# A change to a kernel

A Trainium2 kernel in raw Bass. Each change is traced through the code before it is run; then its result is given, and at the end why.

## The inputs

From the reference program:

~~~python
kernel_name = 'mk_decoder_postln_d2_seqx_r4_19e76b'
~~~

The reference program's inputs, by name, type and shape:

~~~text
x: float32 [4, 512, 512]
fside_BxS2xS2_0: float32 [4, 512, 512]
ctx_1024: float32 [4, 512, 256]
L0_attn_in_proj_w: float32 [2048, 512]
L0_attn_conv_w: float32 [1024, 4]
L0_attn_conv_b: float32 [1024]
L0_attn_x_proj_w: float32 [160, 1024]
L0_attn_dt_proj_w: float32 [1024, 128]
L0_attn_dt_proj_b: float32 [1024]
L0_attn_A_log: float32 [1024, 16]
L0_attn_D: float32 [1024]
L0_attn_out_proj_w: float32 [512, 1024]
L0_ffn_w_gate: float32 [2048, 512]
L0_ffn_w_up: float32 [2048, 512]
L0_ffn_w_down: float32 [512, 2048]
L1_attn_mu_x: float32 [512]
L1_attn_Wx1: float32 [512, 160]
L1_attn_Wx2: float32 [5, 32, 512]
L1_attn_Wr: float32 [512, 256]
L1_attn_Ww1: float32 [512, 64]
L1_attn_Ww2: float32 [64, 256]
L1_attn_bw: float32 [256]
L1_attn_Wk: float32 [512, 256]
L1_attn_Wv: float32 [512, 512]
L1_attn_Wg: float32 [512, 512]
L1_attn_bonus: float32 [32, 8]
L1_attn_gn_w: float32 [16]
L1_attn_gn_b: float32 [16]
L1_attn_Wo: float32 [512, 512]
L1_xattn_in_proj_w: float32 [512, 256]
L1_xattn_conv_w: float32 [512, 1, 4]
L1_xattn_conv_b: float32 [512]
L1_xattn_x_proj_w: float32 [48, 512]
L1_xattn_dt_proj_w: float32 [512, 16]
L1_xattn_dt_proj_b: float32 [512]
L1_xattn_A_log: float32 [512, 16]
L1_xattn_D: float32 [512]
L1_ffn_Wr: float32 [512, 8]
L1_ffn_Wg: float32 [8, 512, 352]
L1_ffn_Wu: float32 [8, 512, 352]
L1_ffn_Wd: float32 [8, 352, 512]
L1_ffn_Sg: float32 [512, 1408]
L1_ffn_Su: float32 [512, 1408]
L1_ffn_Sd: float32 [1408, 512]
L1_ffn_Wsg: float32 [512, 1]
~~~

## The kernel

This version passes the check below. Parts that the changes do not touch are left out, as marked.

~~~python
from contextlib import ExitStack, contextmanager
from itertools import zip_longest
import concourse.bass as bass
from concourse import mybir
F32 = mybir.dt.float32
BF16 = mybir.dt.bfloat16
ALU = mybir.AluOpType
ACT = mybir.ActivationFunctionType
AX = mybir.AxisListType
P = 128
T = 512
HT = T // 2
# ... lines 13 to 59 left out
        slot, at = down_place(tiles, p)
# ... lines 61 to 99 left out
        self.at = {slot: n for n, slot in enumerate(order)}
# ... lines 101 to 124 left out
class WeightSplitter:
    SEMAPHORES = [f"landed{i}" for i in range(SPLIT_RING)] + [f"stored{i}" for i in range(SPLIT_RING)] + ["high", "low_dve", "low_pool", "low_act", "rest"]
    def __init__(self, source, split, whole, parts, slots, pool_share, banks=None):
        self.source, self.split, self.whole, self.parts, self.slots = source, split, whole, parts, slots
# ... lines 129 to 131 left out
    def begin(self, sems):
        self.landed, self.stored = sems[0:SPLIT_RING], sems[SPLIT_RING:2 * SPLIT_RING]
        self.high_done, self.low_dve, self.low_pool, self.low_act, self.rest = sems[2 * SPLIT_RING:]
# ... lines 135 to 145 left out
    def rest_part(self, pe, n, ident, minus):
        before = sum(self.by_pe(i) for i in range(n))
# ... lines 148 to 150 left out
        for c in range(-(-self.columns[n] // T)):
            at = slice(c * T, min((c + 1) * T, self.columns[n]))
            bank = self.banks[:, c, 0:at.stop - at.start]
            pe.matmul(bank, ident, self.whole[n % SPLIT_RING][:, at], start=True, stop=False)
            mm = pe.matmul(bank, minus, self.parts[n % SPLIT_RING][:, 0, at], start=False, stop=True)
        mm.then_inc(self.rest, 1)
    def take_rest(self, act, n):
        act.wait_ge(self.rest, sum(self.by_pe(i) for i in range(n + 1)))
        at = slice(0, self.columns[n])
        act.activation(self.parts[n % SPLIT_RING][:, 1, at], self.banks.rearrange("p c t -> p (c t)")[:, at], ACT.Copy).then_inc(self.low_act, 1)
    def move(self, sp, between=None):
        count = len(self.slots)
        for n in range(count + 3):
# ... lines 164 to 170 left out
            if n >= 3:
                self.wait_low(sp, n - 3)
                at = slice(0, self.columns[n - 3])
                sp.dma_start(self.split[self.slots[n - 3]][:, :, at],
                             self.parts[(n - 3) % SPLIT_RING][:, :, at]).then_inc(self.stored[(n - 3) % SPLIT_RING], 16)
        for i in range(SPLIT_RING):
            sp.wait_ge(self.stored[i], 16 * len(range(i, count, SPLIT_RING)))
    def high_part(self, act, n):
# ... lines 179 to 181 left out
        at = slice(0, self.columns[n])
        act.activation(self.parts[n % SPLIT_RING][:, 0, at], self.whole[n % SPLIT_RING][:, at], ACT.Copy).then_inc(self.high_done, 1)
    def low_part(self, engine, n):
        engine.wait_ge(self.high_done, n + 1)
        at = slice(0, self.columns[n])
        engine.tensor_tensor(self.parts[n % SPLIT_RING][:, 1, at], self.whole[n % SPLIT_RING][:, at], self.parts[n % SPLIT_RING][:, 0, at],
# ... lines 188 to 190 left out
def high(x):
    flat = x.bitcast(BF16)
    if len(x.shape) == 3:
        return flat.rearrange("p k (t two) -> p k t two", two=2)[:, :, :, 1]
    return flat.rearrange("p (t two) -> p t two", two=2)[:, :, 1]
def low(engine, out, x):
    return engine.tensor_tensor(out, x, high(x), ALU.subtract)
def halves(region):
    return region.bitcast(BF16)
def product(k, pe, out, w, at, m, x_hi, x_lo, start, stop, rows=P, tell=False):
    rows = rows if isinstance(rows, slice) else slice(0, rows)
    w_hi, w_lo = w[rows, 0, at:at + m], w[rows, 1, at:at + m]
# ... lines 203 to 207 left out
def keep_busy(k, pe, bank, count):
    for _ in range(count):
        pe.matmul(k.ps[:, bank, :], k.identb, k.identb[:, None, :].broadcast_to([P, 4, P]), start=True, stop=True)
def stream_block(k, sp, slots_end, last=NSLOTS):
    k.w.load_until(sp, slots_end, RING - 1, last)
class ScanInputs:
    def __init__(self, k, which, source, banks, slots, dt_banks=None, row_banks=None, ready=False):
# ... lines 215 to 222 left out
        self.ts, self.ts_lo = k.bc[0:self.TR, 7168:7168 + T], halves(k.hh[0][0:self.TR, 0:T // 2])
# ... lines 224 to 248 left out
    def take_low(self, act):
        act.wait_ge(self.ts_mm, 1)
        act.activation(self.ts, self.bank(0)[0:self.TR, :], ACT.Copy).then_inc(self.ts_in, 1)
        act.wait_ge(self.bcs_mm, 1)
        act.activation(self.k.scan_rows, self.bank(1), ACT.Copy).then_inc(self.bcs_in, 1)
# ... lines 254 to 262 left out
    def act_row(self, act, r):
        act.wait_ge(self.row_mm, r + 1)
        act.activation(self.row(r), self.row_bank(r), ACT.Copy, scale=16.0).then_inc(self.row_in, 1)
# ... lines 266 to 274 left out
    def split_low(self, dve):
        dve.wait_ge(self.ts_in, 1)
        low(dve, self.ts_lo, self.ts).then_inc(self.tsplit, 1)
# ... lines 278 to 291 left out
    def build_spread(self, pool):
        k = self.k
        pool.tensor_copy(k.spread.rearrange("p (s c) -> p s c", c=32),
                         k.pick[:, :, None].broadcast_to([P, 2 * GRP, 32])).then_inc(self.spread, 1)
    def split_x(self, pool, j):
        pool.wait_ge(self.xs, j + 1)
        low(pool, self.ylo[:, j, :], self.y[:, j, :]).then_inc(self.ysplit, 1)
    def weights(self, pe, name):
        return self.k.w.wait(pe, self.slots[name])
    def low_product(self, pe, c):
        k, width = self.k, self.TR + P
        if c < 6:
            wt, n = self.weights(pe, "low"), c
# ... lines 305 to 307 left out
        for out, at, m, done in ((self.bank(0)[0:self.TR, :], n * width, self.TR, self.ts_mm),
                                 (self.bank(1), n * width + self.TR, P, self.bcs_mm)):
            mm = product(k, pe, out, wt, at, m, high(self.y[:, c, :]), self.ylo[:, c, :], c == 0, c == self.J - 1, tell=(at == n * width))
# ... lines 311 to 314 left out
    def dt_product(self, pe, j):
        k = self.k
        wt = self.weights(pe, "dt")
        at = 0 if self.which == 0 else 2 * KM * P
# ... lines 319 to 324 left out
        product(k, pe, self.dt_bank(j), wt, at + j * P, P, high(self.ts), self.ts_lo, True, True, rows=self.TR,
# ... lines 326 to 341 left out
        at = P * (r // GRP)
        pe.matmul(self.row_bank(r), self.k.spread[q, at:at + P], self.k.scan_rows[q, :], start=True, stop=True).then_inc(self.row_mm, 1)
def first_preparation(nc, k, slot, last, splitter):
    with ExitStack() as ctx:
# ... lines 346 to 349 left out
        s = ScanInputs(k, 0, lambda j: k.projected[:, j, :], (4, 5), {"low": W_PREP0, "dt": W_PREP0 + 1})
# ... lines 351 to 359 left out
        def _(pe):
            for j in range(J0):
# ... lines 362 to 364 left out
                for c in range(KM):
                    if j == 0:
                        pe.wait_ge(xsplit, c + 1)
                    mm = product(k, pe, k.ps[:, j % 4, :], wt, ((j % 3) * KM + c) * P, P, high(k.first_x[:, c, :]),
# ... lines 369 to 379 left out
        def _(act):
            for j in range(J0):
                act.wait_ge(proj, j + 1)
                act.activation(k.projected[:, j, :], k.ps[:, j % 4, :], ACT.Copy).then_inc(copied, 1)
# ... lines 384 to 409 left out
        def _(dve):
            for c in range(KM):
                low(dve, k.first_x_lo[:, c, :], k.first_x[:, c, :]).then_inc(xsplit, 1)
# ... lines 413 to 421 left out
def second_preparation(nc, k, slot, last, sources, store=None):
    with ExitStack() as ctx:
        def sem(name):
            return k.sem(f"second_{name}")
        xsplit, proj, copied, gproj, gated, gsplit, mgate, msplit = [
            sem(n) for n in ("xsplit", "proj", "copied", "gproj", "gated", "gsplit", "mgate", "msplit")]
        ctx_in, res_in, weights_in, stored = [sem(n) for n in ("ctx_in", "res_in", "weights_in", "stored")]
        here = store is None
        s = ScanInputs(k, 1, lambda j: k.bc[:, j * T:(j + 1) * T], (4, 5), {"low": W_PREP1 + 2})
# ... lines 431 to 435 left out
        ym_lo = halves(k.held[:, 0:4, :].rearrange("p j t -> p (j t)")).rearrange("p (j t) -> p j t", t=T)
        rlo = halves(k.held[:, 4:6, :].rearrange("p j t -> p (j t)")).rearrange("p (j t) -> p j t", t=T)
# ... lines 438 to 458 left out
        def _(pe):
            def project(j):
# ... lines 461 to 463 left out
                for c in range(KI1):
                    if j == 0:
                        pe.wait_ge(xsplit, c + 1)
                    mm = product(k, pe, k.ps[:, 4 + j % 2, :], wt, (j * KI1 + c) * P, P, high(k.ctxT[:, c, :]), xlo[:, c, :],
                                 c == 0, c == KI1 - 1, tell=(c == 0))
                mm.then_inc(proj, 1)
            def gate(j):
                wt = k.w.wait(pe, W_PROJ + 3 + j // 3)
                if j >= 2:
                    pe.wait_ge(gated, j - 1)
                for c in range(KM):
                    if j == 0:
                        pe.wait_ge(gsplit, c + 1)
                    mm = product(k, pe, gate_bank(j), wt, ((j % 3) * KM + c) * P, P, high(residual[:, c, :]), rlo[:, c, :],
# ... lines 478 to 481 left out
            def mix(j):
                wt = k.w.wait(pe, mixer_slots[j // 3])
                pe.wait_ge(msplit, j + 1)
                for m in range(KM):
                    product(k, pe, k.ps[:, m, :], wt, ((j % 3) * KM + m) * P, P, high(k.y0[:, j, :]), ym_lo[:, j, :],
# ... lines 487 to 527 left out
        def _(act):
            def copy_x(j):
                act.wait_ge(proj, j + 1)
                act.activation(s.source(j), k.ps[:, 4 + j % 2, :], ACT.Copy).then_inc(copied, 1)
            def gate_silu(j):
                act.wait_ge(gproj, j + 1)
                act.activation(gates_in[:, j, :], gate_bank(j), ACT.Silu).then_inc(gated, 1)
# ... lines 535 to 561 left out
        def _(pool):
            def mixer_low(j):
                pool.wait_ge(mgate, j + 1)
                low(pool, ym_lo[:, j, :], k.y0[:, j, :]).then_inc(msplit, 1)
# ... lines 566 to 581 left out
        def _(dve):
            def gate(j):
                if here:
                    dve.wait_ge(gated, j + 1)
# ... lines 586 to 589 left out
            for c in range(KI1):
                low(dve, xlo[:, c, :], k.ctxT[:, c, :]).then_inc(xsplit, 1)
            if here:
# ... lines 593 to 595 left out
                for c in range(KM):
                    low(dve, rlo[:, c, :], residual[:, c, :]).then_inc(gsplit, 1)
# ... lines 598 to 606 left out
                s.other_taps(dve, 0)
                s.other_taps(dve, 1)
                norm.centred(dve)
                s.other_taps(dve, 2)
                s.other_taps(dve, 3)
                gate(3)
                gate(4)
                norm.scaled(dve)
            for j in range(3 if here else 5, J0):
                gate(j)
            s.split_low(dve)
def hidden_and_scan(nc, k, tag, tiles, slot, which, gated, last, splitter=None, early=()):
    J = None if which is None else (J0, J1)[which]
    if which is not None:
        y, dt, dtx, rate, skip = (k.y0, k.dt0, k.dtx0, k.a0, k.d0) if which == 0 else (k.y1, k.dt1, k.dtx1, k.a1, k.d1)
    blocks = 0 if J is None else 4 * J
    pieces = down_pieces(tiles) if tiles else 0
    NB = len(k.states)
    LAG = lag(tiles) if tiles else 0
    steps = max(blocks + 2, pieces + LAG)
    with ExitStack() as ctx:
        def sem(name):
            return k.sem(f"{tag}_{name}")
        if splitter:
            splitter.begin([sem(n) for n in splitter.SEMAPHORES])
        def split_now(step, lag=0):
            if not splitter or step >= blocks:
                return []
            count = len(splitter.slots)
            first, end = [at * (count + 2) // blocks for at in (step, step + 1)]
            return [n - lag for n in range(first, end) if 0 <= n - lag < count]
        gate_mm, up_mm, th, silu, hid, weighted = [sem(n) for n in ("gate_mm", "up_mm", "th", "silu", "hid", "weighted")]
# ... lines 639 to 645 stand in the diff
        t2 = k.moe_t if gated else k.ffn_t
        xlo = k.moe_xlo if gated else k.ffn_xlo
        held, held_lo = k.held, k.held_lo
        HELD = 2 * CHUNK
        dt_bank, dtx_bank, y_bank = [k.ps[:, i, :] for i in range(3)]
        def last_chunk(p):
            return p >= pieces - KM
        def down_bank(p):
            return k.ps[:, 3 + p % KM if last_chunk(p) else 7, :]
        def gate_bank(jt):
            return k.ps[:, 3 + jt % 2, :]
        def up_bank(jt):
            return k.ps[:, 5 + jt % 2, :]
        def states(s):
            return k.states[s % NB]
        def quartet(s):
            return states(s).rearrange("p (n t) -> p n t", n=GRP)
        carried = gated and blocks > 0
        made = 1 if carried else 0
        def weight_bank(e):
            return k.ps[:, 0 if blocks else e % 3, :]
        def new_weights(jt):
            if blocks:
                return weight_spreads(jt)
            return [(0, P, e) for e in range(NEXP + 1) if expert_tiles(e)[0] == jt]
        def weight_pieces(jt):
            if blocks:
                return [(0, P, 0)]
            return expert_pieces(jt) if jt < ROUTED else [(0, P, NEXP)]
        @blk.sync
        def _(sp):
            stream_block(k, sp, slot + (hidden_slots(tiles) if tiles else 0), last)
# ... lines 678 to 680 left out
        def _(pe):
            def spread_dt(s):
# ... lines 683 to 685 left out
                pe.matmul(dt_bank, k.headmean[at, :], dt[at, s // 4, :], start=True, stop=True).then_inc(dt_mm, 1)
            def spread_dtx(s):
# ... lines 688 to 696 left out
                pe.matmul(dtx_bank, k.headmean[at, :], source, start=True, stop=True).then_inc(dtx_mm, 1)
            def reduce_quad(j):
# ... lines 699 to 701 left out
                for n in range(GRP):
                    for i in range(4):
                        mm = pe.matmul(y_bank[32 * i:32 * i + 32, :], k.headmean[:, 0:32], quartet(4 * j + i)[:, n, :],
                                       start=(n == 0), stop=(n == GRP - 1), skip_group_check=True)
                mm.then_inc(reduced, 1)
            def gate(jt):
                wt = k.w.wait(pe, slot + jt)
                if jt >= 2:
                    pe.wait_ge(silu, jt - 1)
                for c in range(KM):
                    mm = product(k, pe, gate_bank(jt), wt, c * P, P, high(k.xr[:, c, :]), xlo[:, c, :], c == 0, c == KM - 1,
                                 tell=(c == 0))
                mm.then_inc(gate_mm, 1)
            def up(jt):
                wt = k.w.wait(pe, slot + jt)
                if jt >= 2:
                    pe.wait_ge(hid, jt - 1)
                for c in range(KM):
                    mm = product(k, pe, up_bank(jt), wt, (KM + c) * P, P, high(k.xr[:, c, :]), xlo[:, c, :], c == 0, c == KM - 1)
                mm.then_inc(up_mm, 1)
            def down_piece(p):
                at_slot, at = down_place(tiles, p)
                wt = k.w.wait(pe, slot + at_slot)
                chunk = chunk_tiles(tiles, p // KM)
                pe.wait_ge(hidlo, chunk[-1] + 1)
                if p >= 1 and not last_chunk(p):
                    pe.wait_ge(taken, p)
                for r, j in enumerate(chunk):
                    j %= HELD
                    mm = product(k, pe, down_bank(p), wt, at + r * P, P, high(held[:, j, :]), held_lo[j], r == 0, r == len(chunk) - 1,
                                 tell=(r == 0))
                mm.then_inc(down, 1)
# ... lines 734 to 753 stand in the diff
                gate(0)
            if blocks and not carried:
                spread_dt(1)
            if blocks:
                spread_dtx(1)
# ... lines 759 to 764 stand in the diff
                if step + 2 < blocks and not carried:
                    spread_dt(step + 2)
                if gated and 1 <= step < tiles:
                    spread_weights(step)
                if step + 1 < tiles:
                    gate(step + 1)
                    up(step + 1)
                for n in split_now(step, 1):
                    if splitter.by_pe(n):
                        splitter.rest_part(pe, n, k.ident, k.minus)
                if step % 4 == 0 and 4 <= step <= blocks:
                    reduce_quad(step // 4 - 1)
                if LAG <= step + 1 < pieces + LAG:
                    down_piece(step + 1 - LAG)
                if step + 1 < tiles:
                    k.w.done()
        @blk.scalar
        def _(act):
            def fetch(s):
                if s == blocks // 2:
                    act.wait_ge(late_sum, 1)
                act.wait_ge(scanned, s - 1)
                rows = dt[32 * (s % 4):32 * (s % 4) + 32, s // 4, 1:T]
                for g in range(4):
                    act.dma_start(k.da[s % 2][32 * g:32 * g + 32, 0, 1:T], rows).then_inc(dt_in[s % 2], 16)
            def decays(s):
                def exponential(n, source):
                    return act.activation(k.da[s % 2][:, n, 1:T], source, ACT.Exp, scale=rate[:, GRP * s + n:GRP * s + n + 1])
                if carried:
                    if s >= 2:
                        act.wait_ge(dt_in[s % 2], 64 * (s // 2))
# ... lines 796 to 807 left out
            def gate_curve(jt):
# ... lines 809 to 811 left out
                if gated:
# ... lines 813 to 838 left out
        def _(dve):
            def inputs(s):
# ... lines 841 to 843 left out
                dve.tensor_tensor(quartet(s), dtx_bank[:, None, :].broadcast_to([P, GRP, T]), k.in_rows, ALU.mult).then_inc(inp, 1)
# ... lines 845 to 860 left out
            def times_up(jt):
# ... lines 862 to 865 left out
                dve.scalar_tensor_tensor(out=held[:, jt % HELD, :], in0=t2[jt % 2], scalar=1.0 if gated else 0.5, in1=up_bank(jt),
                                         op0=ALU.mult, op1=ALU.mult).then_inc(hid, 1)
            def times_weight(jt):
                h = held[:, jt % HELD, :]
                dve.wait_ge(hid, jt + 1)
                dve.wait_ge(spread_mm, sum(len(new_weights(t)) for t in range(jt + 1)))
                for a, b, e in weight_pieces(jt):
                    op = dve.tensor_tensor(h[a:b, :], h[a:b, :], weight_bank(e)[a:b, :], ALU.mult)
                op.then_inc(weighted, 1)
            def low_part(jt):
                dve.wait_ge(weighted if gated else hid, jt + 1)
                low(dve, held_lo[jt % HELD], held[:, jt % HELD, :]).then_inc(hidlo, 1)
# ... lines 878 to 884 left out
                    dve.tensor_tensor(k.xc[:, m, :], k.xc[:, m, :], down_bank(p), ALU.add).then_inc(taken, 1)
            if which == 0 and not made:
                inputs_of(0)
            if tiles and not gated:
                for c in range(KM):
                    low(dve, xlo[:, c, :], k.xr[:, c, :]).then_inc(xsplit, 1)
            if blocks:
                inputs(0)
            for step in range(steps):
                if step < blocks:
                    scan(step)
                    for n in split_now(step, 1):
                        if not splitter.by_pe(n):
                            splitter.low_part(dve, n)
                if step + 1 < blocks:
                    inputs(step + 1)
                if LAG <= step < pieces + LAG:
                    take_down(step - LAG)
                if step % 4 == 1 and 5 <= step <= blocks + 1:
                    finish_y(step // 4 - 1)
                if step < tiles and not gated:
                    silu_gate(step)
                if step < tiles:
                    times_up(step)
                if gated and step < tiles:
                    times_weight(step)
                if step < tiles:
                    low_part(step)
                if carried and step == 1:
                    half = slice(J // 2, J)
                    dve.tensor_tensor(dt[:, half, :], dt[:, half, :], dtx[:, half, :], ALU.add).then_inc(late_sum, 1)
                if which == 0 and step % 4 == 2 and step + 2 < blocks:
# ... lines 917 to 922 stand in the diff
class LayerNorm:
    def __init__(self, k, tag, parts, residual, mean_bank, var_bank, shared=False):
        self.shared = shared
        self.k, self.parts, self.residual, self.mean_bank, self.var_bank = k, parts, residual, mean_bank, var_bank
        self.res, self.mean, self.cent, self.sq, self.var, self.ln, self.rs, self.out = [
            k.sem(f"{tag}_{n}") for n in ("res", "mean", "cent", "sq", "var", "ln", "rs", "out")]
        self.factor = [k.row[:, h * HT:(h + 1) * HT] for h in range(2)]
    def half(self, region, h, pair):
        return region[:, 2 * pair:2 * pair + 2, h * HT:(h + 1) * HT]
    def over(self, row):
        return row[:, None, :].broadcast_to([P, 2, HT])
    def means(self, pe):
        k = self.k
        for h in range(2):
            for c in range(KM):
                pe.wait_ge(self.res, 2 * h + c // 2 + 1)
                mm = pe.matmul(self.mean_bank[h], k.meanmat[:], k.xc[:, c, h * HT:(h + 1) * HT], start=(c == 0), stop=(c == KM - 1))
                if c == 0:
                    k.w.tell(mm)
            mm.then_inc(self.mean, 1)
    def variances(self, pe):
        k = self.k
        for h in range(2):
            for c in range(KM):
                pe.wait_ge(self.sq, 2 * h + (2 if self.shared else c // 2 + 1))
                mm = pe.matmul(self.var_bank[h], k.meanmat[:], k.xr[:, c, h * HT:(h + 1) * HT], start=(c == 0), stop=(c == KM - 1))
            mm.then_inc(self.var, 1)
    def squares(self, act):
        k = self.k
        for h in range(2):
            for pair in range(2):
# ... lines 954 to 965 left out
    def sums(self, dve):
        for h in range(2):
            for pair in range(2):
                dve.tensor_tensor(self.half(self.k.xc, h, pair), self.half(self.parts, h, pair), self.half(self.residual, h, pair),
# ... lines 970 to 984 left out
def layer_norm(nc, k, tag, parts, slots_end, last, store=None, load=None, ranges=(), residual=None):
    with ExitStack() as ctx:
        stored, loaded, ranged = [k.sem(f"{tag}_{n}") for n in ("stored", "loaded", "ranged")]
        norm = LayerNorm(k, tag, parts, k.xr if residual is None else residual, [k.ps[:, 4 + h, 0:HT] for h in range(2)],
# ... lines 989 to 1017 left out
def norm_and_steps(nc, k, tag, parts, slots_end, last):
    with ExitStack() as ctx:
        norm = LayerNorm(k, tag, parts, k.xr, [k.ps[:, 4 + h, 0:HT] for h in range(2)], [k.ps[:, 6 + h, 0:HT] for h in range(2)])
# ... lines 1021 to 1064 left out
def quant_linear(nc, k, tag, kt, xt, wt, w_range, hidden, slots_end, last):
    with ExitStack() as ctx:
        def sem(name):
            return k.sem(f"{tag}_{name}")
# ... lines 1069 to 1091 left out
        def _(dve):
# ... lines 1093 to 1117 left out
            for p in range(4):
                rows = slice(2 * p, 2 * p + 2)
                dve.wait_ge(rounded, 2 * p + 2)
                dve.tensor_scalar(q1[:, rows, :], q1[:, rows, :], ROUND + QMAX, ROUND - QMAX, ALU.min, ALU.max).then_inc(bounded, 1)
                dve.wait_ge(bounded, p + 1)
                dve.tensor_scalar(qb[:, rows, :], q1[:, rows, :], ROUND, None, ALU.subtract).then_inc(q, 1)
# ... lines 1124 to 1137 left out
        def _(act):
# ... lines 1139 to 1142 left out
            for c in range(kt):
                act.activation(ws[:, c, :], wt[:, c, :], ACT.Copy, scale=col(4)[:, c:c + 1]).then_inc(smooth_w, 1)
# ... lines 1145 to 1148 left out
            for s in range(2):
                for f in range(0, kt, 1 + s):
                    act.wait_ge(back, s * kt + f + 1)
                    act.activation(qT[:, s, f, :], psb[:, 4 * s + f, 0:T], ACT.Copy).then_inc(copied, 1)
            act.wait_ge(scale_bc, 1)
            act.activation(k.row[:], k.ps[:, 4, :], ACT.Copy).then_inc(bc_copied, 1)
# ... lines 1155 to 1159 left out
        def _(pe):
            keep_busy(k, pe, 0, 20 if hidden else 10)
            for s, src in enumerate((xs, ws)):
                pe.wait_ge((smooth, smooth_w)[s], kt)
                for c in range(4):
                    for f in range(kt):
                        mm = pe.transpose(k.ps[:, 4 * s + c, f * P:(f + 1) * P], src[:, f, c * P:(c + 1) * P], k.ident[:])
# ... lines 1167 to 1183 left out
            for c in range(4):
                mm = pe.matmul(k.ps[:, 4, c * P:(c + 1) * P], col(7, 8)[:, c:c + 1].broadcast_to([P, P]), k.ident[:],
# ... lines 1186 to 1195 left out
def mix_inputs(nc, k, slot, last):
    with ExitStack() as ctx:
# ... lines 1198 to 1203 left out
        def _(dve):
# ... lines 1205 to 1212 left out
            for i, rows in ((0, P), (1, 32)):
                dve.wait_ge(zdone, i + 1)
                low(dve, k.z_lo[0:rows, i, :], k.z[0:rows, i, :]).then_inc(zsplit, 1)
        @blk.gpsimd
        def _(pool):
            for c in range(KM):
                pool.wait_ge(mixed, c + 1)
                low(pool, k.mx_lo[0][:, c, :], k.mx[0][:, c, :]).then_inc(msplit, 1)
        @blk.tensor
        def _(pe):
            wt = k.w.wait(pe, slot)
            keep_busy(k, pe, 2, 12)
            for c in range(KM):
                pe.wait_ge(msplit, c + 1)
                for i in range(2):
                    mm = product(k, pe, k.ps[0:(P, 32)[i], i, :], wt, c * 160 + i * P, (P, 32)[i], high(k.mx[0][:, c, :]),
# ... lines 1229 to 1233 left out
        def _(act):
            for i, rows in ((0, P), (1, 32)):
                act.wait_ge(zmm, i + 1)
                act.activation(k.z[0:rows, i, :], k.ps[0:rows, i, :], ACT.Tanh).then_inc(zdone, 1)
def mix_projections(nc, k, slot, last, next_x=None):
    with ExitStack() as ctx:
        mus, mult, added, msplit, outp, taken, lowr, lsplit, x_in = [
            k.sem(f"mixp_{n}") for n in ("mus", "mult", "added", "msplit", "outp", "taken", "lowr", "lsplit", "x_in")]
# ... lines 1242 to 1251 left out
        def _(pe):
# ... lines 1253 to 1257 left out
            def mixes(i):
                wt = k.w.wait(pe, slots[i])
                q = 32 * (i % 4)
                for f in range(KM):
                    if i >= 1:
                        pe.wait_ge(mult, (i - 1) * KM + f + 1)
                    product(k, pe, k.ps[:, f, :], wt, f * P, P, high(k.zrow(i)), k.zrow_lo(i), True, True,
                            rows=slice(q, q + 32)).then_inc(mus, 1)
            mixes(0)
            for i in range(5):
# ... lines 1268 to 1272 left out
                if i == 1:
                    bank = free_bank(2)
                    for c in range(KM):
                        mm = product(k, pe, bank[0:64, :], wt, 512 + c * 64, 64, high(m[:, c, :]), m_lo[:, c, :],
# ... lines 1277 to 1279 left out
                    for o in range(2):
                        mm = product(k, pe, free_bank(3 + o), wt, 768 + o * P, P, high(k.lowrank), k.lowrank_lo, True, True, rows=64)
# ... lines 1282 to 1284 left out
                for o in range(2 if i in (0, 2) else 4):
# ... lines 1286 to 1291 left out
                    for c in range(KM):
                        mm = product(k, pe, bank, wt, at + c * P, P, high(m[:, c, :]), m_lo[:, c, :], c == 0, c == KM - 1, tell=(c == 0))
# ... lines 1294 to 1297 left out
        def _(dve):
            for i in range(5):
# ... lines 1300 to 1304 left out
                for f in range(KM):
                    dve.wait_ge(added, i * KM + f + 1)
                    low(dve, k.mx_lo[i % 2][:, f, :], k.mx[i % 2][:, f, :]).then_inc(msplit, 1)
                if i == 1:
                    dve.wait_ge(lowr, 1)
                    low(dve, k.lowrank_lo, k.lowrank).then_inc(lsplit, 1)
        @blk.gpsimd
        def _(pool):
# ... lines 1313 to 1316 left out
            if next_x is not None:
                pool.wait_ge(x_in, 16)
                for c in range(KM):
                    low(pool, k.xn_lo[:, c, :], k.xn[:, c, :])
        @blk.scalar
        def _(act):
            dst = [k.rr[:, 0, :], k.rr[:, 1, :], None, k.ew[:, 0, :], k.ew[:, 1, :], k.kk[:, 0, :], k.kk[:, 1, :]]
            dst += [k.vv[:, o, :] for o in range(4)]
            for n in range(15):
                act.wait_ge(outp, n + 1)
                bank = k.ps[:, 4 + n % 4, :]
                if n == 2:
                    act.activation(k.lowrank[:], bank[0:64, :], ACT.Tanh).then_inc(lowr, 1)
                    act.wait_ge(lowr, 1)
                    act.activation(k.junk[:, 0:1], k.eps[:, 0:1], ACT.Copy).then_inc(taken, 1)
                elif n in (3, 4):
                    act.activation(dst[n], bank, ACT.Exp, bias=k.bw[:, n - 3:n - 2]).then_inc(taken, 1)
                elif n < 11:
                    act.activation(dst[n], bank, ACT.Copy).then_inc(taken, 1)
                else:
                    act.activation(k.gg[:, n - 11, :], bank, ACT.Silu).then_inc(taken, 1)
def mix_scan(nc, k, ahead, last):
    with ExitStack() as ctx:
# ... lines 1340 to 1348 left out
        def read_states(engine, g, a, b):
            quartet = lambda region: region.rearrange("p (v t) -> p v t", v=4)[:, a:b, :]
            return engine.tensor_tensor(quartet(kvb[g % NB]), quartet(k.hh[g % 2][:, 0:2048]),
                                        k.rr[:, g % 2, None, :].broadcast_to([P, b - a, T]), ALU.mult)
# ... lines 1353 to 1364 left out
        def _(act):
# ... lines 1366 to 1369 left out
            if ahead:
                for n in range(J0):
                    act.wait_ge(proj, n + 1)
                    act.activation(k.projected[:, n, :], project_bank(n), ACT.Copy).then_inc(taken, 1)
# ... lines 1374 to 1392 left out
        def _(dve):
# ... lines 1394 to 1397 left out
            for m in range(KM):
                low(dve, k.vv_lo[:, m, :], k.vv[:, m, :]).then_inc(vsplit, 1)
# ... lines 1400 to 1405 left out
            for g in range(G):
# ... lines 1407 to 1410 left out
                dve.tensor_tensor(kvb[g % NB].rearrange("p (v t) -> p v t", v=4), k.ps[:, 4:8, :],
                                  k.kk[:, q, None, :].broadcast_to([P, 4, T]), ALU.mult).then_inc(kv, 1)
# ... lines 1413 to 1429 left out
        def _(pe):
            def spread(g):
# ... lines 1432 to 1435 left out
                for i in range(4):
                    sel = k.key_rows_b[32 * i:32 * i + 32, q, :]
                    row = slice(32 * i, 32 * i + 32)
                    mm = pe.matmul(k.ps[:, 4 + i, :], sel, high(k.vv[row, m, :]), start=True, stop=False)
# ... lines 1440 to 1456 left out
            def project(n):
# ... lines 1458 to 1460 left out
                for c in range(KM):
                    mm = product(k, pe, project_bank(n), wt, ((n % J0 % 3) * KM + c) * P, P, high(k.xn[:, c, :]), k.xn_lo[:, c, :],
# ... lines 1463 to 1480 left out
def close_batch(nc, k, ahead, last):
    with ExitStack() as ctx:
        def sem(name):
            return k.sem(f"close_{name}")
# ... lines 1485 to 1493 left out
        s = ScanInputs(k, 0, lambda j: k.projected[:, j, :], (6, 7), {"low": W_PREP0, "dt": W_PREP0 + 1}, (6, 7, 2, 3), (4, 5, 6, 7)) if ahead else None
        blk = ctx.enter_context(nc.Block())
        o = k.oo
        S = k.xc[:, 0, :]
# ... lines 1498 to 1513 left out
        def _(pe):
            def mix(c):
                wt = k.w.wait(pe, W_WO + c // 2)
                pe.wait_ge(gsplit, c + 1)
                for m in range(KM):
                    mm = product(k, pe, k.ps[:, m, :], wt, ((c % 2) * KM + m) * P, P, high(o[:, c, :]), k.vv_lo[:, c, :],
# ... lines 1520 to 1524 left out
            for c in range(KM):
                mm = pe.matmul(k.ps[:, 4, :], k.headmean[:], o[:, c, :], start=(c == 0), stop=(c == KM - 1))
            mm.then_inc(mean, 1)
            keep_busy(k, pe, 0, 18)
            for c in range(KM):
                pe.wait_ge(sq, c + 1)
                mm = pe.matmul(k.ps[:, 5, :], k.headmean[:], k.xc[:, c, :], start=(c == 0), stop=(c == KM - 1))
# ... lines 1532 to 1547 left out
            for c in range(4):
                for f in range(KM):
                    mm = pe.transpose(k.ps[:, c, f * P:(f + 1) * P], k.xr[:, f, c * P:(c + 1) * P], k.ident[:])
# ... lines 1551 to 1574 left out
            for c in range(4):
                mm = pe.matmul(k.ps[:, 1, c * P:(c + 1) * P], k.xc[:, 1, c * P:(c + 1) * P], k.ident[:],
# ... lines 1577 to 1580 left out
        def _(act):
            def share(c):
                act.activation(k.offset[:, c, :], k.gg[:, c, :], ACT.Copy, scale=k.gnb[:, c:c + 1])
                act.activation(k.gg[:, c, :], k.gg[:, c, :], ACT.Copy, scale=k.gnw[:, c:c + 1]).then_inc(scaled, 1)
# ... lines 1585 to 1612 left out
                s.silu(act, J0 - 2)
            after_mixer.factors(act)
            if ahead:
                s.silu(act, J0 - 1)
            for c in range(4):
                act.wait_ge(turned, c + 1)
                act.activation(k.xc[:, c, :], k.ps[:, c, :], ACT.Silu).then_inc(zg, 1)
            if ahead:
                s.take_low(act)
                for j in range(4):
                    s.magnitude(act, j)
            after_states.squares(act)
            if ahead:
                s.magnitude(act, 4)
                s.magnitude(act, 5)
            after_states.factors(act)
            if ahead:
                s.magnitude(act, 6)
                s.magnitude(act, 7)
                s.exponential(act, 0)
                s.exponential(act, 1)
                s.logarithm(act, 0)
                s.logarithm(act, 1)
                act.preload_act_table(ACT.Exp)
            act.wait_ge(ex, 1)
            act.activation(buf(8, 1), logit_bank[:, :, NEXP:NEXP + 1], ACT.Tanh, scale=0.5).then_inc(sgd, 1)
            act.activation(buf(0), buf(0), ACT.Exp).then_inc(exd, 1)
            if ahead:
                act.wait_ge(first_in[0], 64)
                for n in range(1, GRP):
                    a = act.activation(k.da[0][:, n, 1:T], k.da[0][:, 0, 1:T], ACT.Exp, scale=k.a0[:, n:n + 1])
                a.then_inc(first_decays, 1)
# ... lines 1645 to 1651 stand in the diff
                pool.wait_ge(out, c + 1)
                low(pool, k.vv_lo[:, c, :], o[:, c, :]).then_inc(gsplit, 1)
            if ahead:
                s.build_spread(pool)
                for j in range(3):
                    s.split_x(pool, j)
            for c in range(KM):
                split_out(c)
            if ahead:
                for j in range(3, J0):
                    s.split_x(pool, j)
        @blk.vector
        def _(dve):
            step = [0]
            def chain(ins):
                step[0] += 1
                ins.then_inc(st, 1)
                dve.wait_ge(st, step[0])
            def over(col):
                return col.broadcast_to([P, 4, NEXP])
            if ahead:
                s.other_taps(dve, 0)
                s.other_taps(dve, 1)
            dve.wait_ge(mean, 1)
            for c in range(KM):
                dve.tensor_tensor(o[:, c, :], o[:, c, :], k.ps[:, 4, :], ALU.subtract).then_inc(cent, 1)
            for c in range(KM):
                dve.wait_ge(sq, c + 1)
                dve.wait_ge(scaled, c + 1)
                dve.tensor_tensor(o[:, c, :], o[:, c, :], k.gg[:, c, :], ALU.mult).then_inc(gat, 1)
            if ahead:
                s.other_taps(dve, 2)
# ... lines 1684 to 1735 left out
            rank = k.rank[:, None, :].broadcast_to([P, 4, NEXP])
# ... lines 1737 to 1747 left out
            copies = lambda region, w: region[:, :, None, :].broadcast_to([P, 4, 4, w])
            chain(dve.tensor_tensor(weights[:, :, :, 0:NEXP], copies(buf(6), NEXP), copies(buf(3), NEXP), ALU.mult))
            dve.wait_ge(sgd, 1)
            dve.tensor_scalar(weights[:, :, :, NEXP:NEXP + 1], copies(buf(8, 1), 1), 1.0, 0.5, ALU.add, ALU.mult).then_inc(gates, 1)
            for c in range(KM):
                low(dve, k.moe_xlo[:, c, :], k.xr[:, c, :])
            if ahead:
                dve.wait_ge(s.dtsum, 1)
                dve.tensor_tensor(k.dtx_now[:, 0, :], k.dt0[:, 0, :], k.y0[:, 0, :], ALU.mult)
def set_constants(nc, k, params_src, squares_src, loads):
    with ExitStack() as ctx:
        p_in, ready, rate, neg, loaded = [k.sem(f"const_{n}") for n in ("p_in", "ready", "rate", "neg", "loaded")]
        blk = ctx.enter_context(nc.Block())
        @blk.sync
        def _(sp):
            sp.dma_start(k.params[:], params_src).then_inc(p_in, 16)
            sp.dma_start(k.squares[:], squares_src).then_inc(p_in, 16)
            for dst, src in loads:
                sp.dma_start(dst, src).then_inc(loaded, 16)
            sp.wait_ge(loaded, 16 * len(loads))
        @blk.gpsimd
        def _(pool):
            pool.memset(k.da[0][:, :, 0:1], 0.0)
            pool.memset(k.da[1][:, :, 0:1], 0.0).then_inc(ready, 1)
            pool.memset(k.magic[:], ROUND)
            pool.memset(k.eps[:], EPS_LN).then_inc(ready, 1)
        @blk.scalar
        def _(act):
            act.wait_ge(p_in, 32)
            act.activation(k.a0, k.a0, ACT.Exp)
            act.activation(k.a1, k.a1, ACT.Exp).then_inc(rate, 1)
        @blk.vector
        def _(dve):
            dve.wait_ge(p_in, 32)
# ... lines 1782 to 1787 stand in the diff
            dve.tensor_scalar(k.a1, k.a1, -16.0, None, ALU.mult).then_inc(neg, 1)
def split_weights(nc, k, splitter):
    with ExitStack() as ctx:
        splitter.begin([k.sem(f"split_{n}") for n in splitter.SEMAPHORES])
        blk = ctx.enter_context(nc.Block())
        @blk.sync
        def _(sp):
            splitter.move(sp)
        @blk.scalar
        def _(act):
            for n in range(len(splitter.slots)):
                splitter.high_part(act, n)
        @blk.vector
        def _(dve):
            for n in range(len(splitter.slots)):
                if not splitter.by_pool(n):
                    splitter.low_part(dve, n)
        @blk.gpsimd
        def _(pool):
            for n in range(len(splitter.slots)):
                if splitter.by_pool(n):
                    splitter.low_part(pool, n)
def decoder(nc, xT, guwT, ctxT, wstream, params, squares, out):
    with ExitStack() as ctx:
        k = Core()
        def sb(name, shape, dt=F32):
            h = ctx.enter_context(nc.sbuf_tensor(name, shape, dt))
            return h[:, :, :] if len(shape) == 3 else h[:, :]
        r0 = sb("r0", [P, 16384])
        r1 = sb("r1", [P, 6144])
        k.r0 = r0
        tiles = lambda reg, a, n: reg[:, a:a + n * T].rearrange("p (j t) -> p j t", t=T)
        k.y0, k.held, k.dt0, k.dtx0 = [tiles(r0, i * 4096, 8) for i in range(4)]
        k.delta, k.vv, k.gg, k.oo = [tiles(r0, i * 2048, 4) for i in range(4)]
        k.rr, k.kk, k.ew, k.rbk = [tiles(r0, 8192 + i * 1024, 2) for i in range(4)]
        k.lowrank = r0[0:64, 12288:12288 + T]
        k.junk = r0[:, 12800:12801]
        k.y1, k.dt1, k.dtx1 = [tiles(r1, i * 2048, 4) for i in range(3)]
# ... lines 1826 to 1832 stand in the diff
        k.zrow = lambda i: k.z[32 * (i % 4):32 * (i % 4) + 32, i // 4, :]
        k.zrow_lo = lambda i: k.z_lo[32 * (i % 4):32 * (i % 4) + 32, i // 4, :]
        k.lowrank_lo = halves(r0[0:64, 13312:13568])
        k.next_x = tiles(r0, 12288, KM)
        k.xr, k.xc = [sb(n, [P, KM, T]) for n in ("xr", "xc")]
        k.ctxT = sb("ctxTs", [P, 2, T])
        k.da = [sb(f"da{i}", [P, GRP, T]) for i in range(2)]
        k.hh = [sb(f"hh{i}", [P, GRP * T + 8]) for i in range(2)]
        k.bc = sb("bc", [P, 8192])
        k.mx = [tiles(k.bc, i * 2048, 4) for i in range(2)]
        k.mx_lo = [halves(k.bc[:, 4096 + i * 1024:5120 + i * 1024]).rearrange("p (c t) -> p c t", t=T) for i in range(2)]
        k.vv_lo = k.mx_lo[0]
        k.first_x = tiles(k.bc, 4096, 4)
        k.guw = k.first_x
        k.offset = tiles(k.bc, 5120, KM)
        k.stage = [r1[:, 5120:5632], r1[:, 5632:6144], k.bc[:, 5120:5632], k.bc[:, 5632:6144]]
        k.guw_range, k.ctx_range = r0[:, 14848:14848 + KM], r0[:, 14848 + KM:14848 + KM + 2]
        k.first_x_lo = halves(k.bc[:, 6144:7168]).rearrange("p (c t) -> p c t", t=T)
        k.y_lo = halves(k.hh[1][:, 0:2048]).rearrange("p (c t) -> p c t", t=T)
        k.row = sb("row", [P, T])
        held_more = sb("held_more", [P, CHUNK, T], BF16)
        k.dtx_now = k.ctxT
        held_ctx = halves(sb("held_first", [P, 2 * T])).rearrange("p (c t) -> p c t", t=T)
        k.held_lo = [held_ctx[:, i, :] for i in range(CHUNK)] + [held_more[:, i, :] for i in range(CHUNK)]
        k.ffn_t = [k.row, r0[:, 1024:1024 + T]]
        k.moe_t = [k.row, r1[:, 5632:5632 + T]]
        k.states = [k.hh[0][:, 0:GRP * T], k.hh[1][:, 0:GRP * T], k.bc[:, 4096:4096 + GRP * T], k.bc[:, 6144:6144 + GRP * T],
                    r0[:, 12288:12288 + GRP * T], r0[:, 14336:14336 + GRP * T]]
        k.scan_rows = k.hh[0][:, 256:256 + T]
        k.spread = k.hh[0][:, 768:768 + 2 * P]
        k.in_rows, k.out_rows = [tiles(k.bc, i * 2048, GRP) for i in range(2)]
        k.key_rows_b = sb("key_rows_b", [P, 2, P], BF16)
        k.eps = sb("eps", [P, 1])
        k.warm = sb("warm", [P, 1])
        k.magic = sb("magic", [P, 1])
        k.params = sb("params_sb", [P, NPARAM])
        k.squares = sb("squares_sb", [P, 7, P])
# ... lines 1870 to 1875 stand in the diff
            return k.params[:, at:at + n]
        k.cw0, k.cb0, k.dtb0, k.d0, k.a0 = [param(n) for n in ("cw0", "cb0", "dtb0", "d0", "alog0")]
        k.cw1, k.cb1, k.dtb1, k.d1, k.a1 = [param(n) for n in ("cw1", "cb1", "dtb1", "d1", "alog1")]
        k.mu, k.bw, k.bonus, k.gnw, k.gnb = [param(n) for n in ("mu", "bw", "bonus", "gnw", "gnb")]
        k.wr, k.rank, k.pick = param("wr"), param("rank"), param("pick")
        ring = ctx.enter_context(nc.sbuf_tensor("ring", [P, RING, 2, SLOT], BF16))[:, :, :, :]
        k.gates_dram = nc.dram_tensor("gates_dram", (P, J0, T), F32, kind="Internal").ap()
        wsplit = nc.dram_tensor("wsplit", (NSLOTS, P, 2, SLOT), BF16, kind="Internal").ap()
        k.ps = ctx.enter_context(nc.psum_tensor("ps", [P, 8, T], F32))[:, :, :]
        @contextmanager
        def cleared(order=None):
            with ExitStack() as own:
                held, outer = [], k.sem
                def sem(name):
                    held.append(own.enter_context(nc.semaphore(name)))
                    return held[-1]
                if order is not None:
                    k.w = WeightStream(wsplit, ring, [sem(f"w_landed{i}") for i in range(RING)], sem("w_used"), order)
                k.sem = sem
                yield
                k.sem = outer
                with nc.Block() as blk:
                    @blk.gpsimd
                    def _(pool):
                        for s in held[0::4]:
                            pool.sem_clear(s)
                    @blk.scalar
                    def _(act):
                        for s in held[1::4]:
                            act.sem_clear(s)
                    @blk.vector
                    def _(dve):
# ... lines 1908 to 1913 left out
        k.sem = None
        first_slots = [*range(W_PROJ, W_PROJ + 3), W_PREP0, W_PREP0 + 1]
        with cleared(first_slots):
            set_constants(nc, k, params, squares, [(k.first_x, xT[0])])
            more = halves(k.held[:, 1:4, :].rearrange("p j t -> p (j t)")).rearrange("p (i f) -> p i f", i=2)
            ring_parts = [*(ring[:, i, :, :] for i in range(RING)), more]
            spare = lambda region: [region[:, i * SLOT:(i + 1) * SLOT] for i in range(SPLIT_RING)]
            split_weights(nc, k, WeightSplitter(wstream, wsplit, spare(r1), ring_parts, first_slots, 4))
            part = lambda region: halves(region).rearrange("p (i f) -> p i f", i=2)
            free_parts = [more, part(r0[:, 6144:6144 + SLOT]), *(part(reg[:, 0:3, :].rearrange("p k t -> p (k t)")) for reg in (k.xr, k.xc))]
            more_slots = [n for n in range(NSLOTS) if n not in first_slots][:8]
            first_preparation(nc, k, W_PROJ, W_MOE, WeightSplitter(wstream, wsplit, spare(r1), free_parts, more_slots, 1))
            others = [n for n in range(NSLOTS) if n not in first_slots + more_slots]
            hidden_and_scan(nc, k, "first", 0, W_MOE, 0, False, W_MOE,
                            WeightSplitter(wstream, wsplit, spare(r1), ring_parts, others, 0, k.ps[:, 3:6, :]))
# ... lines 1929 to 1966 left out
def _slots(np, i):
    def pad(*parts):
        s = np.zeros((P, SLOT), np.float32)
        at = 0
        for p in parts:
# ... lines 1972 to 2021 left out
    return np.stack(s)
# ... lines 2023 to 2039 left out
def kernel(**inputs):
# ... lines 2041 to 2047 left out
    squares = np.stack([np.eye(P), np.full((P, P), 1 / T), np.tile(np.eye(32), (4, 4)) / 16, *(np.tile(m, (1, 4)) for m in own),
# ... lines 2049 to 2064 left out
~~~

## The check

Each version is built for the chip and then run in the instruction-level simulator with its race detector on. The run must end, and the outputs must be finite and agree with the reference within bounds. A version can fail by a data race, a semaphore race, a deadlock, NaN or inf, wrong values, a read of memory that it has not written, or a refusal by the build. The simulator fills memory that was never written with NaN and refuses most reads of bytes that still belong to an earlier tile.

## Change 1, to the kernel above

~~~diff
--- before.py
+++ after.py
@@ -639,7 +639,7 @@
         hidlo, xsplit, down, taken = [sem(n) for n in ("hidlo", "xsplit", "down", "taken")]
         dt_mm, dtx_mm, decay, others = [sem(n) for n in ("dt_mm", "dtx_mm", "decay", "others")]
         dt_in = [sem(f"dt_in{i}") for i in range(2)]
-        spread_mm = sem("spread_mm")
+        spread_mm, weight_parts = sem("spread_mm"), sem("weight_parts")
         dtx_in, early_in, late_sum = sem("dtx_in"), sem("early_in"), sem("late_sum")
         inp, scanned, read, reduced, yout = [sem(n) for n in ("inp", "scanned", "read", "reduced", "yout")]
         blk = ctx.enter_context(nc.Block())
@@ -734,20 +734,19 @@
                 if at_slot >= tiles and (p == pieces - 1 or down_place(tiles, p + 1)[0] != at_slot):
                     k.w.done()
             def spread_weights(jt):
-                q = 32 * ((jt + 3) % 4)
+                if jt == 0:
+                    pe.wait_ge(weight_parts, 4)
                 for a, b, e in new_weights(jt):
                     if blocks and jt >= 1:
                         pe.wait_ge(weighted, jt)
                     elif not blocks and e >= 3:
                         pe.wait_ge(weighted, expert_tiles(e - 3)[-1] + 1)
-                    pe.matmul(weight_bank(e)[a:b, :], k.ident[q:q + 32, q + e:q + e + 1].broadcast_to([32, b - a]),
-                              k.weight_rows[q:q + 32, :], start=True, stop=True).then_inc(spread_mm, 1)
+                    pe.matmul(weight_bank(e)[a:b, :], k.stack[0:96, e:e + 1].broadcast_to([96, b - a]),
+                              k.weight_parts, start=True, stop=True).then_inc(spread_mm, 1)
             if blocks and not carried:
                 spread_dt(0)
             if blocks:
                 spread_dtx(0)
-            if gated:
-                spread_weights(0)
             if tiles and not gated:
                 pe.wait_ge(xsplit, KM)
             if tiles:
@@ -759,6 +758,8 @@
             if tiles:
                 up(0)
                 k.w.done()
+            if gated:
+                spread_weights(0)
             for step in range(steps):
                 if 2 <= step + 1 < blocks:
                     spread_dtx(step + 1)
@@ -917,6 +918,16 @@
                     inputs_of(step // 4 + 1)
         @blk.gpsimd
         def _(pool):
+            if gated:
+                rows, rest, parts = k.weight_rows, k.weight_rest, k.weight_parts
+                low(pool, rest, rows).then_inc(weight_parts, 1)
+                pool.wait_ge(weight_parts, 1)
+                pool.tensor_copy(parts[0:32, :], high(rows[0:32, :])).then_inc(weight_parts, 1)
+                pool.wait_ge(weight_parts, 2)
+                pool.tensor_copy(parts[32:64, :], high(rest[32:64, :])).then_inc(weight_parts, 1)
+                pool.wait_ge(weight_parts, 3)
+                low(pool, parts[64:96, :], rest[64:96, :]).then_inc(weight_parts, 1)
+                pool.wait_ge(weight_parts, 4)
             for s in range(blocks):
                 pool.wait_ge(scanned, s + 1)
                 pool.tensor_tensor(quartet(s), quartet(s), k.out_rows, ALU.mult).then_inc(read, 1)
@@ -1645,7 +1656,7 @@
                 act.wait_ge(first_decays, 1)
                 act.activation(k.da[0][:, 0, 1:T], k.da[0][:, 0, 1:T], ACT.Exp, scale=k.a0[:, 0:1])
             act.wait_ge(rows_mm, 1)
-            act.activation(k.weight_rows, k.ps[:, 1, :], ACT.Copy)
+            act.activation(k.weight_rows, k.ps[0:96, 1, :], ACT.Copy)
         @blk.gpsimd
         def _(pool):
             def split_out(c):
@@ -1782,6 +1793,7 @@
             for q in range(2):
                 dve.tensor_copy(k.key_rows_b[:, q, :], k.key_rows[q])
             dve.tensor_scalar(k.minus, k.ident, -1.0, None, ALU.mult)
+            dve.tensor_scalar(k.stack, k.headmean[:, 0:32], 16.0, None, ALU.mult)
             dve.tensor_copy(k.identb, k.ident).then_inc(neg, 1)
             dve.wait_ge(rate, 1)
             dve.tensor_scalar(k.a0, k.a0, -16.0, None, ALU.mult)
@@ -1826,7 +1838,8 @@
         k.z = tiles(r1, 5120, 2)
         k.xn, k.xn_lo = tiles(r1, 2048, KM), halves(r1[:, 4096:5120]).rearrange("p (c t) -> p c t", t=T)
         k.projected = tiles(r0, 12288, J0)
-        k.weight_rows = r1[:, 0:T]
+        k.weight_rows, k.weight_rest = [r1[0:96, i * T:(i + 1) * T] for i in range(2)]
+        k.weight_parts = halves(r1[0:96, 2 * T:2 * T + T // 2])
         k.ffn_xlo = halves(r0[:, 0:1024]).rearrange("p (c t) -> p c t", t=T)
         k.moe_xlo = halves(r1[:, 4608:5632]).rearrange("p (c t) -> p c t", t=T)
         k.z_lo = halves(r0[:, 13568:14080]).rearrange("p (i t) -> p i t", t=T)
@@ -1870,6 +1883,7 @@
         k.ident, k.meanmat, k.headmean = [k.squares[:, i, :] for i in range(3)]
         k.key_sum, k.key_rows = [[k.squares[:, 3 + 2 * i + q, :] for q in range(2)] for i in range(2)]
         k.identb = sb("identb", [P, P], BF16)
+        k.stack = sb("stack", [P, 32], BF16)
         k.minus = halves(k.held[:, 0, 0:P // 2])
         def param(name):
             at, n = PARAMS[name]
~~~

### Trace

1. Hunks in order.
 - Semaphores of `hidden_and_scan`: `weight_parts` is added beside `spread_mm`.
 - PE `spread_weights`: the 32-row fp32 product becomes a 96-row bf16 product of `k.stack` and `k.weight_parts`. A wait for 4 is added at jt 0.
 - PE prologue: `spread_weights(0)` moves behind `gate(0)`, `spread_dtx(1)`, `up(0)` and `k.w.done()`.
 - GpSimd: four instructions build `weight_rest` and `weight_parts`, ahead of the scan loop.
 - `close_batch`: ACT copies 96 rows of bank 1 instead of 128.
 - `set_constants`: DVE writes `k.stack` from `headmean`.
 - `decoder`: `weight_rows` is r1[0:96, 0:512], `weight_rest` r1[0:96, 512:1024], `weight_parts` the bf16 view of r1[0:96, 1024:1280], and a new buffer `stack` is [P, 32] bf16.

2. Values of the selector. `np.tile(np.eye(32), (4, 4)) / 16` is the third square, and `headmean` is index 2. Times 16.0 it gives exactly 1 at row 32i+c of column c, and 0 elsewhere; both are exact in bf16. Column e over rows 0 to 95 therefore selects rows e, 32+e and 64+e. The 32 columns suffice if e reaches NEXP, since the old code indexed `q + e` inside a 32-row copy as well.

3. Do the three rows add up to the weight? `copies(...)` fills four copies, and the transposing product puts `weights` columns onto rows, so rows e, 32+e and 64+e of bank 1 hold the same value w.
 - Row e of parts is `high(rows)`, the upper 16 bits of w.
 - `rest` is w − high(w) on all 96 rows. Row 32+e of parts is `high(rest[32:64])`.
 - Row 64+e is `low(pool, parts[64:96, :], rest[64:96, :])`, rest − high(rest).
 Truncation leaves at most 16 significant bits in rest and about 8 in the last part, so each part fits bf16 and the fp32 sum in PSUM gives w back. Each group of 32 partitions uses its own copy, so no instruction moves data across partitions. Values close.

4. Could unused rows of a 32-group poison the sum? The old contraction also covered all 32 rows of a copy with zeros in the selector, so a NaN in one copy would have reached its products. q was 96, 0, 32 or 64 by jt, and over all the tiles the products covered every copy. Finite leftovers stay finite through the subtractions, and times 0 they vanish.

5. Ordering on GpSimd. The Trainium skill's GPSIMD page says consecutive Pool instructions are no barrier where another core's partitions are read.
 - `low(pool, rest, rows)` raises `weight_parts` to 1, then comes the wait for 1.
 - The copy into parts[0:32] raises it to 2, then the wait for 2.
 - The copy of high(rest[32:64]) raises it to 3, then the wait for 3.
 - The last `low` raises it to 4, then the wait for 4.
 Both readers of rest stand behind the wait for 1. Only GpSimd increments, one instruction at a time, so each wait can be met by one set of increments only. PE's `wait_ge(weight_parts, 4)` needs all four completions. Later jt values come after it in PE's program. No SBUF or semaphore race here.

6. Who writes rows before GpSimd reads? ACT does, in `close_batch`: `act.activation(k.weight_rows, k.ps[0:96, 1, :], ACT.Copy)`, behind `rows_mm`, in an earlier block. The reader changes from PE to GpSimd; the handover rests on the end of the block, which all engines pass. How the block's end is built is not printed. GpSimd touches only SBUF in the new lines; ACT makes the PSUM read.

7. Deadlock after the move? In a gated call with blocks, PE now runs spread_dtx(0), gate(0), spread_dtx(1), up(0), done, spread_weights(0). DVE calls `inputs(0)` before its loop; at step 0 it runs scan(0), inputs(1), times_up(0), times_weight(0). `times_weight(0)` needs `spread_mm` 1 or more. The PE instructions now in front of the spread are those for gate(0), up(0) and the first two dtx spreads. gate(0) and up(0) skip their jt >= 2 waits. spread_dtx(1) can need bank 1 released by inputs(0), and inputs(0) precedes times_weight(0). Nothing printed before the spread needs `weighted`. GpSimd's prologue waits on its own increments only, and its scan loop follows. For jt 2 PE waits `weighted` 2, which DVE gives at step 1. In the middle, jt 5 waits for 5, given at step 4; the last spread follows the same pattern. No cycle.

8. `spread_mm` count. DVE expects the sum of `len(new_weights(t))` up to jt. PE still runs one increment per piece, in the same order of jt, so the totals agree.

9. Banks. With blocks the weights use bank 0; gate uses 3 and 4, up 5 and 6, dtx bank 1. When `carried`, spread_dt is skipped, so bank 0 has only the weights. Without blocks, e % 3 gives banks 0 to 2, and jt 0's write precedes every DVE read of it. For the next use of a bank, the `weighted` wait stays. The moved call meets no new tenant.

10. Legality of the product. The stationary operand is [96, b − a] bf16 with a zero column step, the moving one [96, 512] bf16, starting at partition 0, with an fp32 output of one bank. The output ranges a:b are unchanged. Is a full-height row tile with a 32-column output at a later quadrant allowed? `reduce_quad` does it with `y_bank[32 * i:32 * i + 32, :]` and 128 rows. The TensorE page allows fast weight load a column step from -1,023 to 1,024, which includes 0. GpSimd operands start at 0, 32 or 64 with 32 partitions, or at 0 with 96. `high` and `low` receive 2-D regions and take the 2-D branch.

11. `k.w.done()` before the spread: the new products do not call `tell`, and their weights do not come from the ring, so moving them past `done` leaves the ring's bookkeeping untouched.

12. `k.stack`: DVE writes it after `dve.wait_ge(p_in, 32)`, before `identb`. Its readers are in much later blocks. The `neg` increments are unchanged.

13. Live data at r1 columns 512 to 1279. `y1` (0:2048) shares them; its scan is which == 1, while a gated call with blocks is carried and uses y0, dt0 and dtx0. `xn` starts at 2048, `moe_xlo` at 4608, `moe_t[1]` at 5632. The parts end at 1280, so none of these overlap. Loads through `early` and the batch loop are left out, so the printed lines show no tenant but cannot list all.

14. Space. SLOT is 1536 (three tiles seen as two bf16 halves), RING 3, CHUNK at most 4. Bytes per partition: r0 65536, r1 24576, xr and xc 16384, ctxT 4096, da 16384, hh 16448, bc 32768, row 2048, held_more 4096, held_first 4096, key_rows_b 512, three small 12, squares 3584, ring 18432, identb 256. The sum is 209228. Against about 212,800 this leaves about 3,600 for params and the 64 new bytes. params would need more than about 880 columns to overflow; its printed groups suggest a few hundred, though NPARAM is left out.

15. Semaphores. One more is held per call inside `cleared`, against the 256 on the core, of which some are reserved. Where the batch's `cleared` regions begin and end is left out, so this total cannot be formed.

16. Weighing. No printed line yields a fault. The riskiest new access is PE's read of `weight_parts`, closed by the wait for 4 over a chain that waits after each GpSimd step. The remaining doubts are a hidden tenant of r1 512:1280 and the semaphore total. The forecast is a pass.

Verdict before the run: it passes the check (chance of passing: 84 in 100).

### Result

The version passed the check.

## Why change 1 passed

A near version failed with a data race:

~~~text
RaceCondition: Serialization hazard (Pool instruction with Q7 core 0 reading SBUF partitions 32-47 then Pool instruction with Q7 core 2 reading SBUF partitions 32-47): the earlier instruction is Pool instruction #142 and engine Pool is only synchronized with Pool instructions through #140 when the current instruction issues; two Q7 cores both reading, or both writing, the same 16 SBUF partitions at the same time can corrupt data and hang the Pool engine (seen on trn2 hardware). Make the Pool engine wait for the earlier instruction's completion before it issues the current one.
Earlier instruction:
[cut]
~~~

From that version to this one:

~~~diff
--- before.py
+++ after.py
@@ -922,8 +922,11 @@
                 rows, rest, parts = k.weight_rows, k.weight_rest, k.weight_parts
                 low(pool, rest, rows).then_inc(weight_parts, 1)
+                pool.wait_ge(weight_parts, 1)
                 pool.tensor_copy(parts[0:32, :], high(rows[0:32, :])).then_inc(weight_parts, 1)
-                pool.wait_ge(weight_parts, 1)
+                pool.wait_ge(weight_parts, 2)
                 pool.tensor_copy(parts[32:64, :], high(rest[32:64, :])).then_inc(weight_parts, 1)
+                pool.wait_ge(weight_parts, 3)
                 low(pool, parts[64:96, :], rest[64:96, :]).then_inc(weight_parts, 1)
+                pool.wait_ge(weight_parts, 4)
             for s in range(blocks):
                 pool.wait_ge(scanned, s + 1)
~~~

The easiest place to break is the order between the short GpSimd steps and the full-height scan. In a Pool compute instruction the Q7 cores are counted from the operand's start partition. The copy reading `rest[32:64, :]` therefore has core 0 on partitions 32-47. An operand starting at partition 0, such as `quartet(s)` in the scan loop, has core 2 there.

The near version's message names exactly that pair of cores, with Pool instruction #142 as the earlier one and Pool synchronised only through #140. #142 fits the `rest[32:64, :]` copy and #140 the first `low`. The later instruction is cut; it is likely the first scan `tensor_tensor`. In the near version only `pool.wait_ge(weight_parts, 1)` stood among the four steps, and the scan loop's first wait, for `scanned` 1, says nothing of their completion.

Here `pool.wait_ge(weight_parts, 3)` covers that copy. `pool.wait_ge(weight_parts, 4)` covers the last `low`, where core 0 reads 64-79 and the scan would use core 4; the near run reported no such pair. The first `low` starts at 0 and is separated from the shifted copies by the wait for 1. The deciding rule comes from the message: two cores must not both read, or both write, the same 16 partitions at once.

The trace in hindsight. The forecast was right, and step 5 decided it, but for a narrower reason. It tested only stale reads: "Both readers of rest stand behind the wait for 1" is true, yet that is the one wait the near version already had. The core shift from start partition 0 to 32 or 64 was never traced, nor was the pair with the scan loop; the listed waits for 1, 3 and 4 close both.

The byte sum in step 14 recounts to 209228, leaving about 3,600. Steps 12 and 13 rest on left-out calls, step 14 on NPARAM, step 15 on the left-out `cleared` regions. The pass settles the doubts about space, semaphore count and a hidden tenant of r1 512:1280, for the simulator and build only; a chip was not run.

To carry over. When Pool instructions on operands that start at different partitions follow one another, map the Q7 cores from each start and check for a completion wait wherever two different cores meet on the same 16 partitions, even if both only read.
